# A change to a kernel

A Trainium2 kernel in raw Bass. Each change is traced through the code before it is run; then its result is given, and at the end why.

## The inputs

From the reference program:

~~~python
kernel_name = 'mk_adaln_attn_ffn_d2_seqx_r4_b45e8d'
~~~

The reference program's inputs, by name, type and shape:

~~~text
x: float32 [4, 512, 256]
cond_64: float32 [4, 64]
fside_16xSxS_0: float32 [16, 512, 512]
mask_BxS_bf1: bool [4, 512]
mask_BxS_bk0: bool [4, 512]
L0_cond_g_norm: float32 [256]
L0_cond_Wq: float32 [256, 1024]
L0_cond_Wkv: float32 [256, 128]
L0_cond_q_scale: float32 [64]
L0_cond_k_scale: float32 [64]
L0_cond_null_attn_bias: float32 [16]
L0_cond_w0: float32 [1, 256]
L0_cond_b0: float32 [256]
L0_cond_g0: float32 [256]
L0_cond_w1: float32 [256, 256]
L0_cond_b1: float32 [256]
L0_cond_g1: float32 [256]
L0_cond_w2: float32 [256, 16]
L0_cond_b2: float32 [16]
L0_cond_Wout: float32 [1024, 256]
L0_cond_g_out: float32 [256]
L0_attn_wq: float32 [256, 256]
L0_attn_wk: float32 [256, 256]
L0_attn_wv: float32 [256, 256]
L0_attn_wo: float32 [256, 256]
L0_cond2_wt: float32 [8, 256]
L0_cond2_wg: float32 [8, 64]
L0_cond2_w_gate: float32 [8, 256, 128]
L0_cond2_w_up: float32 [8, 256, 128]
L0_cond2_w_down: float32 [8, 128, 256]
L0_cond2_sw_gate: float32 [256, 256]
L0_cond2_sw_up: float32 [256, 256]
L0_cond2_sw_down: float32 [256, 256]
L0_ffn_w1_w: float32 [1024, 256]
L0_ffn_w1_s: float32 [1024]
L0_ffn_w2_w: float32 [1024, 256]
L0_ffn_w2_s: float32 [1024]
L0_ffn_h1_w: float32 [1024, 1024]
L0_ffn_h1_s: float32 [1024]
L0_ffn_h2_w: float32 [1024, 1024]
L0_ffn_h2_s: float32 [1024]
L0_ffn_w3_w: float32 [256, 1024]
L0_ffn_w3_s: float32 [256]
L1_cond_g_in: float32 [256]
L1_cond_null_attn_bias: float32 [16]
L1_cond_Wq: float32 [256, 1024]
L1_cond_Wkv: float32 [256, 128]
L1_cond_Wo: float32 [1024, 256]
L1_cond_g_out: float32 [256]
L1_attn_wq: float32 [256, 256]
L1_attn_bq: float32 [256]
L1_attn_wk: float32 [256, 256]
L1_attn_bk: float32 [256]
L1_attn_wv: float32 [256, 256]
L1_attn_bv: float32 [256]
L1_attn_wo: float32 [256, 256]
L1_attn_bo: float32 [256]
L1_cond2_wt: float32 [8, 256]
L1_cond2_wg: float32 [8, 64]
L1_cond2_w_gate: float32 [8, 256, 128]
L1_cond2_w_up: float32 [8, 256, 128]
L1_cond2_w_down: float32 [8, 128, 256]
L1_cond2_sw_gate: float32 [256, 256]
L1_cond2_sw_up: float32 [256, 256]
L1_cond2_sw_down: float32 [256, 256]
L1_ffn_attention_mask: float32 [4, 1, 1024, 1024]
L1_ffn_position_ids: int32 [4, 1024]
L1_ffn_router_w: float32 [256, 1]
L1_ffn_router_b: float32 [1]
L1_ffn_wq: float32 [256, 256]
L1_ffn_wk: float32 [256, 256]
L1_ffn_wv: float32 [256, 256]
L1_ffn_wo: float32 [256, 256]
L1_ffn_w1: float32 [256, 1024]
L1_ffn_w2: float32 [1024, 256]
L1_ffn_ln1: float32 [256]
L1_ffn_ln2: float32 [256]
~~~

## The kernel

This version passes the check below. Parts that the changes do not touch are left out, as marked.

~~~python
from contextlib import ExitStack
import numpy as np
import concourse.bass as bass
from concourse import mybir
ALU = mybir.AluOpType
ACT = mybir.ActivationFunctionType
AX = mybir.AxisListType
F32 = mybir.dt.float32
BF16 = mybir.dt.bfloat16
U8 = mybir.dt.uint8
F32R = mybir.dt.float32r
I32 = mybir.dt.int32
U32 = mybir.dt.uint32
P = 128
B = 4
S = 512
NT = S // P
D = 256
DC = D // P
# ... lines 20 to 22 left out
MC = INNER // P
# ... lines 24 to 57 left out
    def emptied(self, item):
        return self.free[self.at[item][0]]
    def take(self, engine, item):
        k, turn = self.at[item]
        engine.wait_ge(self.full[k], turn + 1)
        return self.banks[k]
# ... lines 64 to 71 left out
        ins = dve.bn_stats(st[:, t, :], src(t))
    link(ins)
    for t in range(tiles):
        ins = dve.bn_aggr(mv[:, t, :], st[:, t, :])
# ... lines 76 to 80 left out
SET = MC // SETS
def quarters(x):
    return x.rearrange("p t (j c) -> p t j c", j=4)
def cond_tiles(nc, ctx, layer):
    sb = lambda n, s, d=F32: ctx.enter_context(nc.sbuf_tensor(f"ca{layer}_" + n, s, d))
    if layer == 0:
        w = {"wq": sb("wq", [P, DC, INNER]), "wkv": sb("wkv", [P, DC, 2 * DH]), "wo": sb("wo", [P, MC, D])}
    else:
        room = sb("room", [P, 3 * NX * D])
        gate, up, down = (room[:, n * NX * D:(n + 1) * NX * D] for n in range(3))
        cut = lambda x, lo, n, rows: x[:, lo:lo + n].rearrange("p (r k) -> p r k", r=rows)
# ... lines 92 to 145 left out
        ins = dve.tensor_reduce(w["wn"][:, c, :].rearrange("p (j c) -> p j c", j=4)[:, :, 2 * s:2 * s + 2],
                                prod[:, 512 * s:512 * s + 512].rearrange("p (j e d) -> p j e d", j=4, d=DH), AX.X, ALU.add)
# ... lines 148 to 152 left out
    def take(which, *shape):
        n, o = int(np.prod(shape)), used[which]
        used[which] += n
        x = spare[which][:, o:o + n]
        return x if len(shape) == 1 else x.rearrange("p (a b) -> p a b", b=shape[1])
    r = {"h": take(0, NP, D), "hT": take(0, DC, NPOS), "pos": take(0, NP)}
    r.update({n: take(0, D) for n in ("w0", "b0", "g0", "b1", "g1")})
    r.update(w1=take(1, DC, D), w2=take(1, DC, H), tab=take(1, NPOS)[0:H], b2=take(1, 1)[0:H])
# ... lines 161 to 171 left out
def cond_attention(nc, env, w, layer, later=None, gated=None):
    L0 = layer == 0
    X, PS, ident, a, hTs = env["X"], env["PS"], env["ident"], env["dram"], env["hTs"]
    U = MC * NT
    N = B * U
    with ExitStack() as ctx:
        sb = lambda n, s, d=F32: ctx.enter_context(nc.sbuf_tensor(f"cb{layer}_" + n, s, d))
# ... lines 179 to 186 left out
        QT = (gated["room"] if L0 else sb("QT0", [P, MC, S]), sb("QT1", [P, MC, S]))
# ... lines 188 to 193 left out
        if L0:
            sc = sb("sc", [P, 3, 2, S])
            toep, sq, nr = sb("toep", [P, H, S]), sb("sq", [P, SET, S]), sb("nr", [P, S])
# ... lines 197 to 213 left out
        def first(v):
# ... lines 215 to 492 left out
        def vector_program(dve):
# ... lines 494 to 575 left out
            def biased(v):
# ... lines 577 to 580 left out
                for e in range(2):
                    k = place(2 * m + e)
                    dve.tensor_tensor_reduce(out=biases(v, e), in0=PS[:, 2 * (v % 2) + e, 0:n], in1=biases(v, e),
                                             scale=-1.0, scalar=sneg[:, b % 2, t, k:k + 1], op0=ALU.add, op1=ALU.min,
# ... lines 585 to 880 left out
        def scalar_program(act):
            def queries(b, m):
# ... lines 883 to 887 left out
                act.activation(sq[:, m % SET, :], PS[:, bank, :], ACT.Square).then_inc(sm["ca_sq"], 1)
                act.activation(QT[b % 2][:, m, :], PS[:, bank, :], ACT.Copy).then_inc(ring.emptied(("q", b, m)), 1)
            def key_root(b):
                act.wait_ge(sm["ca_ks"], b + 1)
                act.activation(ks[:, :], ks[:, :], ACT.Sqrt).then_inc(sm["ca_krt"], 1)
# ... lines 893 to 918 left out
            def null_exponential(b):
                act.wait_ge(sm["ca_pd"], b + 1)
                act.activation(pn[:, :, :], pn[:, :, :], ACT.Exp).then_inc(sm["ca_pn"], 1)
# ... lines 922 to 929 left out
            def out_root(b):
                act.wait_ge(sm["ca_ovar"], b + 1)
                act.activation(ove[:, :], ove[:, :], ACT.Sqrt).then_inc(sm["ca_ostd"], 1)
            def turn_x(b, c):
                bank = ring.take(act, ("x", b, c))
                act.activation(xnT(b, c), PS[:, bank, :], ACT.Copy,
                               scale=w["g_in"][:, c:c + 1]).then_inc(ring.emptied(("x", b, c)), 1)
            if not L0:
                turn_x(0, 1)
                act.wait_ge(sm["ca_var"], 1)
                act.activation(ve[:, (B - 1) * NT:], ve[:, (B - 1) * NT:], ACT.Sqrt).then_inc(sm["ca_std"], 1)
            def hidden_root(layer):
                act.wait_ge(sm["rp_var"], layer + 1)
                act.activation(r["ve"], r["ve"], ACT.Sqrt).then_inc(sm["rp_std"], 1)
            def hidden_units(layer):
                for t in range(NP):
                    act.wait_ge(sm["rp_norm"], layer * NP + t + 1)
                    act.activation(r["h"][:, t, :], r["h"][:, t, :], ACT.Silu,
                                   scale=r["rstd"][:, t:t + 1]).then_inc(sm["rp_silu"], 1)
# ... lines 949 to 952 left out
            if L0:
# ... lines 954 to 956 left out
                act.activation(r["xve"][:, 0:NT], r["xve"][:, 0:NT], ACT.Sqrt).then_inc(sm["xs_std"], 1)
                move_hidden(0)
                act.wait_ge(sm["cw_sum"], 1)
                act.activation(w["sc"][:, 2:3], w["sc"][:, 1:2], ACT.Sqrt).then_inc(sm["cw_root"], 1)
# ... lines 961 to 970 left out
                for m in range(SET, MC):
                    queries(0, m)
                    if m == MC - 2:
                        act.wait_ge(sm["xs_var"], 2)
                        act.activation(r["xve"][:, NT:2 * NT], r["xve"][:, NT:2 * NT], ACT.Sqrt).then_inc(sm["xs_std"], 1)
                act.wait_ge(sm["xs_var"], 3)
                act.activation(r["xve"][:, 2 * NT:], r["xve"][:, 2 * NT:], ACT.Sqrt).then_inc(sm["xs_std"], 1)
# ... lines 978 to 1017 left out
            for t in range(NT):
                project_out(B - 1, t)
                act.wait_ge(sm["ca_ovar"], B + t)
                act.activation(ove[:, t:t + 1], ove[:, t:t + 1], ACT.Sqrt).then_inc(sm["ca_ostd"], 1)
            bank = ring.take(act, ("h", B - 1, 1))
            act.activation(hTs[:, (B - 1) * DC + 1, :], PS[:, bank, :], ACT.Copy,
                           scale=w["g_out"][:, 1:2]).then_inc(ring.emptied(("h", B - 1, 1)), 1)
# ... lines 1025 to 1091 left out
HC = 4
# ... lines 1093 to 1095 left out
def gated_tiles(nc, ctx):
    sb = lambda n, s, d=F32: ctx.enter_context(nc.sbuf_tensor("ga_" + n, s, d))
    room = sb("room", [P, MC, S])
# ... lines 1099 to 1133 left out
def gated_attention(nc, env, w):
    X, PS, ident, hTs = env["X"], env["PS"], env["ident"], env["hTs"]
    UNITS = 2 * NT
    LAST = UNITS * GROUPS
    with ExitStack() as ctx:
        sb = lambda n, s, d=F32: ctx.enter_context(nc.sbuf_tensor("gb_" + n, s, d))
# ... lines 1140 to 1164 left out
        def tensor_program(pe):
# ... lines 1166 to 1320 left out
            def turn_factors(c):
# ... lines 1322 to 1325 left out
                ins.then_inc(ring.filled(("R", c)), 1)
# ... lines 1327 to 1390 left out
        def vector_program(dve):
# ... lines 1392 to 1488 left out
            def outputs(c):
                dve.wait_ge(sm["gt_O"], c + 1)
                ring.wait_emptied(dve, ("R", c))
# ... lines 1492 to 1534 left out
        def scalar_program(act):
# ... lines 1536 to 1568 left out
            def shifted(n):
                act.wait_ge(sm["gt_a"], n + 1)
                act.activation(aa[:, n % 3], aa[:, n % 3], ACT.Exp).then_inc(sm["gt_ae"], 1)
            def probabilities(n, i):
# ... lines 1573 to 1577 left out
                for e in range(2):
                    act.wait_ge(sm["gt_T"], 2 * (UNITS * n + i) + e + 1)
                    act.activation(pt[:, n % 2, g + e, t, :], PS[:, bank + e, :], ACT.Exp).then_inc(sm["gt_E"], 1)
# ... lines 1581 to 1585 left out
            def turn_factors(c):
# ... lines 1587 to 1589 left out
                act.activation(RS[:, :], PS[:, bank, :], ACT.Copy).then_inc(ring.emptied(("R", c)), 1)
# ... lines 1591 to 1617 left out
        def pool_program(pool):
# ... lines 1619 to 1663 left out
            def factors(n):
                c, o = n // 2, n % 2
                pool.wait_ge(sm["gt_aw"], n + 1)
                if c >= 2 and o == 0:
                    ring.wait_filled(pool, ("R", c - 2))
# ... lines 1669 to 1715 left out
NX = NE + 2
G = 64
DF = 1024
FC = DF // P
def load_small(sp, a, small, sm):
    sp.dma_start(small["cond"][:, :], a["cond_columns"]).then_inc(sm["ex_small"], 16)
    sp.dma_start(small["first"][:, :], a["c_first"]).then_inc(sm["ex_small"], 16)
    for layer in range(2):
        pre = f"L{layer}_cond2_"
        sp.dma_start(small["wt"][layer][:, :, :], a[pre + "wt"].rearrange("(c p) e -> p c e", p=P)).then_inc(sm["ex_small"], 16)
        sp.dma_start(small["wg"][layer][:, :], a[pre + "wg"]).then_inc(sm["ex_small"], 16)
def ffn_tiles(nc, ctx):
    sb = lambda n, s, d=F32: ctx.enter_context(nc.sbuf_tensor("ff_" + n, s, d))
    w = {"w1": sb("w1", [P, DC, DF]), "w2": sb("w2", [P, DC, DF]), "h1": sb("h1", [P, FC, DF]), "h2": sb("h2", [P, FC, DF]),
         "w3": sb("w3", [P, FC, D]), "s3": sb("s3", [P, D])}
# ... lines 1731 to 1733 left out
def load_ffn(sp, a, w, sm):
    for n in ("w1", "w2", "h1", "h2"):
        sp.dma_start(w[n + "_s"][:, :], a[f"L0_ffn_{n}_s"]).then_inc(sm["ff_in"], 16)
    for n, sem in (("w1", "ff_in"), ("w2", "ff_in"), ("h1", "ff_h1in"), ("h2", "ff_h2in"), ("w3", "ff_w3in")):
# ... lines 1738 to 1741 left out
KH = FC // 2
KSEL = S // 8
R = KSEL - 1
# ... lines 1745 to 1750 left out
TILES = 2 * NJ + NE - 1
PAIRS = (TILES + 1) // 2
WROW = 3 * D
# ... lines 1754 to 1767 left out
        bank = self.banks[len(self.at) % len(self.banks)]
# ... lines 1769 to 1776 left out
    def emptied(self, item):
        return self.sm[f"b_free{self.at[item][0]}"]
    def wait_filled(self, engine, item):
        bank, turn = self.at[item]
        engine.wait_ge(self.sm[f"b_full{bank}"], turn + 1)
    def wait_emptied(self, engine, item):
        bank, turn = self.at[item]
        engine.wait_ge(self.sm[f"b_free{bank}"], turn + 1)
    def take(self, engine, item):
        self.wait_filled(engine, item)
        return self.at[item][0]
# ... lines 1788 to 1803 left out
def first_experts(nc, env, later):
    X, PS, ident, a, small = env["X"], env["PS"], env["ident"], env["dram"], env["small"]
    with ExitStack() as ctx:
        sb = lambda n, s, d=F32: ctx.enter_context(nc.sbuf_tensor("eb0_" + n, s, d))
# ... lines 1808 to 1810 left out
        room = later["room"]
# ... lines 1812 to 1818 left out
        g1, g2, sa, ot = sb("g1", [P, FC, S]), sb("g2", [P, FC, S]), sb("sa", [P, 2, S]), sb("ot", [P, 2, D])
# ... lines 1820 to 1825 left out
        warm = sb("warm", [P, 2])
        column_at = sb("column_at", [P, TILES])
        cut = Cutter(flat(wf["h2"][:, :, :]))
# ... lines 1829 to 1833 left out
        cut = Cutter(const)
        tri32, iota, steps, tri8, own, column = cut(P), cut(P), cut(NJ), cut(NE, NE), cut(1), cut(2 * NJ)
        cut = Cutter(flat(sa[:, :, :]))
        slots, prod, over, before = cut(NJ, NE), cut(2, NJ, NE), cut(NE, NJ), cut(NE, NE)
# ... lines 1838 to 1840 left out
        cut = Cutter(flat(ot[:, :, :])[0:1])
# ... lines 1842 to 1845 left out
        cut = Cutter(flat(g1[:, :, :]))
# ... lines 1847 to 1867 left out
        with nc.Block() as block:
            def tensor_program(pe):
# ... lines 1870 to 1990 left out
                def hidden(b):
                    turned_y.wait_emptied(pe, (b, 0))
                    turned_y.wait_emptied(pe, (b, 1))
                    for m in range(FC):
                        for ring, name in ((gates, "w1"), (ups, "w2")):
                            bank = ring.put(pe, (name, b, m))
                            for c in range(DC):
                                ins = pe.matmul(PS[:, bank, :], wf[name][:, c, m * P:m * P + P], yT[:, c, :], start=(c == 0),
                                                stop=(c == DC - 1))
                            ins.then_inc(ring.filled((name, b, m)), 1)
# ... lines 2001 to 2035 left out
                def strassen(b, step):
                    turn = 2 * (2 * b + step - 1)
                    for x in range(2):
# ... lines 2039 to 2042 left out
                        for j in range(2):
                            if step == 1:
                                ups.wait_emptied(pe, ("w2", b, 2 * j + 1))
# ... lines 2046 to 2069 left out
                        for j in range(2):
                            if step == 1:
                                ups.wait_emptied(pe, ("w2", b, KH + 2 * j + 1))
# ... lines 2073 to 2145 left out
            def vector_program(dve):
                link, stats = Chain(dve, sm["mo_chain"]), Chain(dve, sm["cs_chain"])
                first = small["first"][:, :].unsqueeze(1).to_broadcast([P, NJ, NE])
# ... lines 2149 to 2210 left out
                def hot_tiles():
                    dve.tensor_tensor(Hq, iota[:, 0:TILES].unsqueeze(1).to_broadcast([P, 2 * NJ, TILES]),
                                      hi[:, :].unsqueeze(2).to_broadcast([P, 2 * NJ, TILES]), ALU.is_equal).then_inc(sm["mo_tile_hot"], 1)
# ... lines 2214 to 2281 left out
                def gated_half(m, half):
                    item = lambda name: (name, 0, m) if half else (name, "half", m)
                    bank = ups.take(dve, item("w2"))
                    gates.wait_emptied(dve, item("w1"))
                    dve.scalar_tensor_tensor(out=g1[:, m, half * HS:half * HS + HS], in0=PS[:, bank, 0:HS],
                                             scalar=wf["w2_s"][:, m:m + 1], in1=sa[:, m % 2, 0:HS], op0=ALU.mult,
                                             op1=ALU.mult).then_inc(ups.emptied(item("w2")), 1)
# ... lines 2289 to 2293 left out
                def gated_rows(b, m):
                    bank = ups.take(dve, ("w2", b, m))
                    gates.wait_emptied(dve, ("w1", b, m))
                    dve.scalar_tensor_tensor(out=g1[:, m, :], in0=PS[:, bank, :], scalar=wf["w2_s"][:, m:m + 1],
                                             in1=sa[:, m % 2, :], op0=ALU.mult, op1=ALU.mult).then_inc(ups.emptied(("w2", b, m)), 1)
# ... lines 2299 to 2301 left out
                def first_sums(b, step, j):
                    B_, part = halves(step, j)
                    n = group(b, 1, j)
                    if step == 1:
                        ups.wait_emptied(dve, ("w2", b, KH + 2 * j + 1))
# ... lines 2307 to 2413 left out
                dve.tensor_copy(cb, small["cond"][:, :].unsqueeze(2).to_broadcast([G, B, P])).then_inc(sm["mo_cond"], 1)
# ... lines 2415 to 2491 left out
            def scalar_program(act):
# ... lines 2493 to 2536 left out
                def silu_half(m, half):
                    item = lambda name, k: (name, 0, k) if half else (name, "half", k)
                    bank = gates.take(act, item("w1", m))
                    if m >= 2:
                        ups.wait_emptied(act, item("w2", m - 2))
                    elif half:
                        ups.wait_emptied(act, ("w2", "half", FC - 2 + m))
                    act.activation(sa[:, m % 2, 0:HS], PS[:, bank, 0:HS], ACT.Silu, scale=wf["w1_s"][:, m:m + 1])\
                       .then_inc(gates.emptied(item("w1", m)), 1)
# ... lines 2546 to 2548 left out
                def silu(b, m):
                    bank = gates.take(act, ("w1", b, m))
                    if m >= 2:
                        ups.wait_emptied(act, ("w2", b, m - 2))
                    act.activation(sa[:, m % 2, :], PS[:, bank, :], ACT.Silu, scale=wf["w1_s"][:, m:m + 1])\
                       .then_inc(gates.emptied(("w1", b, m)), 1)
                def gelus(step, x, i, half, values):
                    for m in range(2):
                        tile = KH * i + 2 * x + m
                        ins = act.activation((g2 if step == 1 else g1)[:, tile, HS * half:HS * half + HS],
                                             values[:, m * HS:m * HS + HS], ACT.Gelu,
                                             scale=wf[f"h{step}_s"][:, tile:tile + 1])
                    return ins
                def strassen(b, step):
                    for x in range(2):
                        n = group(b, step, x)
                        bank = gates.take(act, ("P1", n))
                        if step == 1:
                            ups.wait_emptied(act, ("w2", b, FC - 2 + x))
# ... lines 2568 to 2587 left out
                act.activation(lg, lg, ACT.Exp).then_inc(sm["mo_exp"], 1)
# ... lines 2589 to 2625 left out
                act.activation(done, done, ACT.Sqrt).then_inc(sm["cs_std"], 1)
# ... lines 2627 to 2719 left out
GB = B // 2
GJ = GB * NT
# ... lines 2722 to 2727 left out
def second_experts(nc, env, wr, sel, out):
    X, PS, ident, a, small, dyn = env["X"], env["PS"], env["ident"], env["dram"], env["small"], env["gathers"]
    with ExitStack() as ctx:
        sb = lambda n, s, d=F32: ctx.enter_context(nc.sbuf_tensor("eb1_" + n, s, d))
        sm = Sems(ctx, nc, SECOND_SEMS + BANK_SEMS + CHOICE_SEMS)
        x_rows, y_rows = env["x_rows"], env["y_rows"]
        room = sb("room", [P, NX * WROW])
        routed = room[:, 0:NE * WROW].rearrange("p (e c n) -> p e c n", c=3, n=D)
        shared = Cutter(room[:, NE * WROW:NX * WROW])
        sw = {"gate": shared(DC, 2, EW), "up": shared(DC, 2, EW), "down": shared(2, D)}
        xs, ms, ST, Y, rest = sel["xs"], sel["ms"], sel["ST"], sel["Y"], sel["rest"]
        xT, yT = sb("xT", [P, GB, DC, S]), sb("yT", [P, DC, S])
        xT2 = flat(sel["ST"][:, :, :]).rearrange("p (b c k) -> p b c k", b=GB, c=DC)
        x_of = lambda b: xT[:, b] if b < GB else xT2[:, b - GB]
# ... lines 2742 to 2747 left out
        lg, sc, pri, sc2 = (sb(n, [P, NJ, NE]) for n in ("lg", "sc", "pri", "sc2"))
        s12 = sb("s12", [P, 2, NJ, NE])
        mx, su, m1, m2, pm, rw = (sb(n, [P, NJ]) for n in ("mx", "su", "m1", "m2", "pm", "rw"))
# ... lines 2751 to 2757 stand in the diff
        L, Hq, Hd = cut(2 * NJ, P, dtype=BF16), cut(2 * NJ, TILES, dtype=BF16), cut(2 * NJ, 2, TILES, dtype=BF16)
        assert cut.used <= 2 * YG * D
        tri, ones = sb("tri", [P, P], BF16), sb("ones", [P, P], BF16)
        ZJ = 2 * NT
        A0, A1, A2 = (sb(n, [P, ZJ + NJ, NE], BF16) for n in ("A0", "A1", "A2"))
        passed, tile_of = sb("passed", [1, TILES, NE - 1]), sb("tile_of", [1, TILES])
        s1, s2 = s12[:, 0], s12[:, 1]
        M, pi = sb("M", [P, S]), sb("pi", [P, B, NT], I32)
        numbers, index = sb("numbers", [P, B * NT]), sb("index", [P, GB], U32)
        rrep, wb, junk = sb("rrep", [P, DC, P]), sb("wb", [P, S]), sb("junk", [P, 2, S])
        own = junk[:, 0, :].rearrange("p (t k) -> p t k", k=P)
        cut = Cutter(flat(junk[:, :, :]))
        slots, prod, over, before = cut(NJ, NE), cut(2, NJ, NE), cut(NE, NJ), cut(NE, NE)
# ... lines 2771 to 2784 stand in the diff
        sT = cut(H, R)
        cut = Cutter(xq[:, :, :, :, :].rearrange("p a b c d -> p (a b c d)"))
        x1, oT, o = cut(GB, D), cut(DC, P), cut(D)
        part = lambda h: slice(KSEL * h, KSEL * h + KSEL)
        pair = lambda i: range(min(2, TILES - 2 * i))
        xg_turn = lambda k: len(range(k % XG, TILES, XG)) + k // XG + 1
# ... lines 2791 to 2794 left out
        gates, ups, back, late = (Turns(sm, uses, k) for k in ((2, 3), (4, 5), (0, 1), (0, 1, 2, 3, 4, 5, 6, 7)))
        wide = lambda v: v[:, :].unsqueeze(2).to_broadcast([P, NJ, NE])
        with nc.Block() as block:
            def tensor_program(pe):
# ... lines 2799 to 2805 left out
                def cond_logits():
                    bank = logit.put(pe, "cond")
                    pe.wait_ge(sm["mo_cond"], 1)
                    for b in range(B):
                        ins = pe.matmul(PS[:, bank, b * NE:b * NE + NE], cb[:, b, :], small["wg"][1][:, :], start=True, stop=True)
                    ins.then_inc(logit.filled("cond"), 1)
                def logits(b):
# ... lines 2813 to 2815 left out
                    for t in range(NT):
                        for c in range(DC):
                            ins = pe.matmul(PS[:, bank, t * NE:t * NE + NE], x_of(b)[:, c, t * P:t * P + P],
                                            small["wt"][1][:, c, :], start=(c == 0), stop=(c == DC - 1))
# ... lines 2820 to 2908 left out
                def chosen_rows(q):
                    bank = late.put(pe, ("xs", q))
                    pe.wait_ge(sm["rc_S"], GB * q + GB)
# ... lines 2912 to 2919 left out
                def mask_columns(q):
                    bank = late.put(pe, ("A", q))
                    pe.wait_ge(sm["rc_mask"], 16 * (q + 1))
                    for kt in range(NT):
                        ins = pe.transpose(PS[:, bank, kt * P:kt * P + P], M[:, kt * P:kt * P + P], ident)
                    ins.then_inc(late.filled(("A", q)), 1)
# ... lines 2926 to 2938 left out
                def turn_normed(q, k):
                    bank = late.put(pe, ("T", q, k))
                    pe.wait_ge(sm["rb_hn"], NORMS[q, k] + 1)
                    for c in range(DC):
                        ins = pe.transpose(PS[:, bank, c * P:c * P + P], hn[:, k, c * P:c * P + P], ident)
                    if k == 0:
                        if q == 0:
                            pe.wait_ge(wr["loaded"]["rw_in"], 16 * 15)
                        late.wait_emptied(pe, ("xs", q))
                        for h in range(GB):
                            ins = pe.matmul(PS[:, bank, D + h:D + h + 1], wr["last"][:, h, :], xs[:, q, D:D + 1], start=True,
                                            stop=True)
                    ins.then_inc(late.filled(("T", q, k)), 1)
# ... lines 2952 to 2975 left out
                def token_scores(q, pair):
                    groups = (2 * pair, 2 * pair + 1)
                    banks = [late.put(pe, ("S", q, gg)) for gg in groups]
                    if pair == 0:
                        for k in range(2):
                            late.wait_emptied(pe, ("qkT", q, k))
                    for ch in range(HC):
                        for gg, bank in zip(groups, banks):
                            rows = slice(32 * gg, 32 * gg + 32)
                            for h in range(GB):
                                ins = pe.matmul(PS[part(h), bank, ch * R:ch * R + R], qkT[rows, 0, ch, part(h)],
                                                qkT[rows, 1, ch, KSEL * h:KSEL * h + R], start=True, stop=True,
                                                tile_position=(32 * gg, KSEL * h))
                            if ch == HC - 1:
                                ins.then_inc(late.filled(("S", q, gg)), 1)
                def turn_probabilities(q):
                    for j in range(HC):
                        bank = late.put(pe, ("pT", q, j))
                        if j == 0:
                            pe.wait_ge(sm["rb_exp"], q + 1)
                        for i in range(HC):
                            ins = pe.transpose(PS[0:R, bank, i * P:i * P + P], sT[:, HC * j + i, :], ident)
                        ins.then_inc(late.filled(("pT", q, j)), 1)
                def mix_values(q):
                    bank = late.put(pe, ("av", q))
                    late.wait_emptied(pe, ("v", q))
                    if q == 0:
                        pe.wait_ge(sm["rb_zero"], 1)
                    for i in range(H):
                        if i % HC == 0:
                            late.wait_emptied(pe, ("pT", q, i // HC))
                        n = HC * (i % HC) + i // HC
                        for h in range(GB):
                            ins = pe.matmul(PS[part(h), bank, n * AV:n * AV + AV], pT[:, i, part(h)], V[:, h, n, :], start=True,
                                            stop=True, tile_position=(0, KSEL * h))
                    ins.then_inc(late.filled(("av", q)), 1)
                def turn_mixed(q):
                    bank = late.put(pe, ("oT", q))
                    late.wait_emptied(pe, ("av", q))
                    for c in range(DC):
                        ins = pe.transpose(PS[:, bank, c * P:c * P + P], o[:, c * P:c * P + P], ident)
                    ins.then_inc(late.filled(("oT", q)), 1)
                def token_out(q):
                    bank = late.put(pe, ("wo", q))
                    late.wait_emptied(pe, ("oT", q))
                    for c in range(DC):
                        ins = pe.matmul(PS[:, bank, 0:D], oT[:, c, :], wr["wo"][:, c, :], start=(c == 0), stop=(c == DC - 1))
                    ins.then_inc(late.filled(("wo", q)), 1)
                def hidden(q, k):
                    bank = late.put(pe, ("h1", q, k))
                    if k == 0:
                        late.wait_emptied(pe, ("T", q, 1))
# ... lines 3028 to 3034 stand in the diff
                    bank = late.put(pe, ("h2", q))
# ... lines 3036 to 3042 stand in the diff
                    rows = slice(KSEL * h, KSEL * h + R)
                    for half in range(2):
                        bank = late.put(pe, ("sc", b, half))
# ... lines 3046 to 3101 left out
                turn_normed(0, 0)
# ... lines 3103 to 3107 left out
                mask_columns(0)
                chosen_mask(0)
                token_scores(0, 0)
                token_scores(0, 1)
                token_weights(3)
# ... lines 3113 to 3139 stand in the diff
                processed(1)
                back_to_rows(2)
                back_to_rows(3)
            def vector_program(dve):
                link, choose, tok = Chain(dve, sm["mo_chain"]), Chain(dve, sm["rc_chain"]), Chain(dve, sm["rb_chain"])
                first = small["first"][:, :].unsqueeze(1).to_broadcast([P, NJ, NE])
# ... lines 3146 to 3164 left out
                def pick(scores, top, chosen):
                    link(dve.tensor_reduce(top[:, :], scores, AX.X, ALU.max))
                    link(dve.tensor_tensor(pri[:, :, :], scores, wide(top), ALU.is_equal))
                    link(dve.tensor_tensor(pri[:, :, :], pri[:, :, :], first, ALU.mult))
# ... lines 3169 to 3207 left out
                def hot_tiles():
                    dve.tensor_tensor(Hq, iota[:, 0:TILES].unsqueeze(1).to_broadcast([P, 2 * NJ, TILES]),
                                      hi[:, :].unsqueeze(2).to_broadcast([P, 2 * NJ, TILES]), ALU.is_equal).then_inc(sm["mo_tile_hot"], 1)
# ... lines 3211 to 3302 left out
                def angles():
                    dve.wait_ge(sm["rc_pos"], 16 * B)
                    dve.wait_ge(wr["loaded"]["rw_in"], 16 * 15)
                    dve.tensor_copy(rrep[:, :, :], wr["router"][:, :].unsqueeze(2).to_broadcast([P, DC, P])).then_inc(sm["rc_rep"], 1)
                    tok(dve.tensor_copy(posf[:, :], pi[:, :, :].rearrange("p b t -> p (b t)")))
                    tok(dve.tensor_tensor(f[:, :, :], posf[:, :].unsqueeze(2).to_broadcast([P, B * NT, HD]),
                                          wr["inv"][:, :].unsqueeze(1).to_broadcast([P, B * NT, HD]), ALU.mult))
# ... lines 3310 to 3322 left out
                def rms(q, k):
                    rows_of = xs[:, q, 0:D] if k == 0 else x1[:, q, :]
                    i = NORMS[q, k]
                    tok(dve.tensor_tensor_reduce(out=sq[:, :], in0=rows_of, in1=rows_of, scale=1.0, scalar=0.0,
                                                 op0=ALU.mult, op1=ALU.add, accum_out=ss[:, i:i + 1]))
                    dve.tensor_scalar(ss[:, i:i + 1], ss[:, i:i + 1], 1 / D, 1e-6, ALU.mult, ALU.add).then_inc(sm["rb_ss"], 1)
                def normed(q, k):
# ... lines 3330 to 3333 left out
                    dve.tensor_scalar(hn[:, k, :], rows_of, rr[:, i:i + 1], None, ALU.mult).then_inc(sm["rb_hn"], 1)
                def turn_normed(q, k):
                    item = ("T", q, k)
                    bank = late.take(dve, item)
                    if k == 0:
                        j = GB * q * NT
                        dve.tensor_tensor(rest[:, j:j + GJ].rearrange("p (h t) -> p h t", h=GB),
# ... lines 3341 to 3347 stand in the diff
                    item = ("qk", q)
                    bank = late.take(dve, item)
                    both = PS[:, bank, :].rearrange("p (h e d) -> p h e d", e=2, d=HD)
# ... lines 3351 to 3362 left out
                def token_scores(q):
                    for gg in range(HC):
                        item = ("S", q, gg)
                        bank = late.take(dve, item)
                        if gg == 0:
                            late.wait_emptied(dve, ("ms", q))
                        dve.scalar_tensor_tensor(out=sT[:, HC * gg:HC * gg + HC, :],
                                                 in0=PS[:, bank, 0:HC * R].rearrange("p (h r) -> p h r", r=R), scalar=0.25,
                                                 in1=ms[:, q, :].unsqueeze(1).to_broadcast([P, HC, R]), op0=ALU.mult,
                                                 op1=ALU.add).then_inc(late.emptied(item), 1)
                    late.wait_emptied(dve, item)
# ... lines 3374 to 3379 stand in the diff
                    inside = PS[:, bank, 0:H * AV].rearrange("p (h d) -> p h d", d=AV)
                    tok(dve.reciprocal(rden[:, :], inside[:, :, AD]))
                    dve.tensor_tensor(o[:, :].rearrange("p (h d) -> p h d", d=AD), inside[:, :, 0:AD],
                                      rden[:, :].unsqueeze(2).to_broadcast([P, H, AD]),
                                      ALU.mult).then_inc(late.emptied(item), 1)
                def token_out(q):
                    item = ("wo", q)
                    bank = late.take(dve, item)
                    dve.tensor_tensor(x1[:, q, :], PS[:, bank, 0:D], xs[:, q, 0:D],
                                      ALU.add).then_inc(late.emptied(item), 1)
                    late.wait_emptied(dve, item)
                def processed(q):
                    item = ("h2", q)
                    bank = late.take(dve, item)
                    dve.tensor_tensor(x2[:, :], PS[:, bank, 0:D], x1[:, q, :], ALU.add).then_inc(late.emptied(item), 1)
                    late.wait_emptied(dve, item)
                    dve.tensor_scalar(pc[:, :], x2[:, :], xs[:, q, D:D + 1], None, ALU.mult).then_inc(sm["rb_proc"], 1)
                def kept_rows(b):
                    for t in range(b * NT, b * NT + NT):
                        ins = dve.scalar_tensor_tensor(out=Y[:, t, 0:D], in0=Y[:, t, 0:D], scalar=rest[:, t:t + 1],
                                                       in1=X[:, t, :], op0=ALU.mult, op1=ALU.add)
                    tok(ins)
# ... lines 3402 to 3413 left out
                dve.tensor_copy(cb[:, :, :], small["cond"][:, :].unsqueeze(2).to_broadcast([G, B, P])).then_inc(sm["mo_cond"], 1)
# ... lines 3415 to 3475 left out
                turn_normed(0, 0)
# ... lines 3477 to 3488 left out
                token_scores(0)
                chosen_rows(1)
                rms(1, 0)
# ... lines 3492 to 3513 stand in the diff
                back_to_rows(2)
                back_to_rows(3)
            def scalar_program(act):
# ... lines 3517 to 3519 left out
                def exponential():
                    act.wait_ge(sm["mo_ready"], 1)
                    act.activation(lg[:, :, :], lg[:, :, :], ACT.Exp).then_inc(sm["mo_exp"], 1)
                def gate_copy(b, e):
# ... lines 3524 to 3527 left out
                    if b < GB:
                        act.activation(lk[:, e, :], PS[:, bank, :], ACT.Copy, scale=0.01)
                        ins = act.activation(gs[:, e, :], PS[:, bank, :], ACT.Relu, scale=0.99)
# ... lines 3531 to 3546 left out
                def copy_pair_gate(i):
# ... lines 3548 to 3551 left out
                    else:
                        ups.wait_emptied(act, ("up", GB - 1, 1))
# ... lines 3554 to 3567 left out
                def mask_columns(q):
                    item = ("A", q)
                    bank = late.take(act, item)
                    act.activation(A[:, :, :], PS[:, bank, :].rearrange("p (t r) -> p t r", t=NT),
                                   ACT.Copy).then_inc(late.emptied(item), 1)
# ... lines 3573 to 3576 left out
                def chosen_mask(q):
                    item = ("ms", q)
                    bank = late.take(act, item)
                    act.activation(ms[:, q, :], PS[:, bank, 0:R], ACT.Copy).then_inc(late.emptied(item), 1)
# ... lines 3581 to 3584 left out
                def root(q, k):
                    i = NORMS[q, k]
                    act.wait_ge(sm["rb_ss"], i + 1)
                    act.activation(ss[:, i:i + 1], ss[:, i:i + 1], ACT.Sqrt).then_inc(sm["rb_std"], 1)
                def token_values(q):
                    item = ("v", q)
                    bank = late.take(act, item)
                    act.activation(V[:, :, :, 0:AD].rearrange("p b h d -> p (b h) d"),
                                   PS[0:R, bank, :].rearrange("p (h d) -> p h d", d=AD),
# ... lines 3594 to 3598 left out
                        act.activation(qkT[:, k, :, :].rearrange("p c r -> p (c r)"), PS[:, bank, :],
                                       ACT.Copy).then_inc(late.emptied(item), 1)
                def token_exponential(q):
# ... lines 3602 to 3608 stand in the diff
                                       ACT.Copy).then_inc(late.emptied(item), 1)
                def turn_mixed(q):
                    item = ("oT", q)
# ... lines 3612 to 3625 stand in the diff
                gate_copy(0, 0)
                copy_x(3, 0)
                gate_copy(0, 1)
# ... lines 3629 to 3644 left out
                copy_shared(2)
                gate_copy(3, 0)
                copy_y(0)
# ... lines 3648 to 3653 stand in the diff
                token_values(0)
                copy_y(3)
                turn_queries(0)
                mask_columns(0)
                chosen_mask(0)
# ... lines 3659 to 3676 stand in the diff
                def leaky(b, e):
                    gates.wait_emptied(pool, ("gate", b, e))
                    pool.tensor_tensor(lk[:, e, :], lk[:, e, :], gs[:, e, :], ALU.add).then_inc(sm["mo_lk"], 1)
# ... lines 3680 to 3700 left out
                pool.tensor_tensor(Hd[:, :, 1, :], Hq, column.unsqueeze(2).to_broadcast([P, 2 * NJ, TILES]),
# ... lines 3702 to 3704 left out
                for k in range(TILES):
# ... lines 3706 to 3709 left out
                    if k == TILES // 2:
# ... lines 3711 to 3759 left out
    sb = lambda n, s, d=F32: ctx.enter_context(nc.sbuf_tensor("cc_" + n, s, d))
# ... lines 3761 to 3778 left out
def chunked_attention(nc, env, w):
    X, PS, ident, hTs = env["X"], env["PS"], env["ident"], env["hTs"]
    N = B * NT
    VW = 32
    with ExitStack() as ctx:
        sb = lambda n, s, d=F32: ctx.enter_context(nc.sbuf_tensor("cd_" + n, s, d))
# ... lines 3785 to 3799 left out
        with nc.Block() as block:
            @block.tensor
            def _(pe):
# ... lines 3803 to 3883 left out
                def finish(s):
# ... lines 3885 to 3889 left out
                    ins.then_inc(mixed.filled(("R", s)), 1)
# ... lines 3891 to 3963 left out
            def _(dve):
# ... lines 3965 to 4022 left out
                def finish(s):
# ... lines 4024 to 4028 left out
                    dve.tensor_tensor(ot, inside[:, :, 0:AD], rden[:, :].unsqueeze(2).to_broadcast([P, H, AD]),
                                      ALU.mult).then_inc(mixed.emptied(("R", s)), 1)
                    mixed.wait_emptied(dve, ("R", s))
# ... lines 4032 to 4103 left out
            def _(act):
# ... lines 4105 to 4110 left out
                def chunk_exponential(b):
                    act.wait_ge(sm["cc_isub"], b + 1)
                    act.activation(si[:, :, :, :], si[:, :, :, :], ACT.Exp).then_inc(sm["cc_iexp"], 1)
                def exponential(s):
                    act.wait_ge(sm["cc_sub"], s + 1)
                    act.activation(pr[:, s % 2], sc[:, s % 2], ACT.Exp).then_inc(sm["cc_exp"], 1)
# ... lines 4117 to 4148 left out
    sb = lambda n, s, d=F32: ctx.enter_context(nc.sbuf_tensor("rw_" + n, s, d))
    w = {n: sb(n, [P, DC, D]) for n in ("wq", "wk", "wv", "wo")}
    w.update(w1=sb("w1", [P, DC, DF]), w2=sb("w2", [P, FC, D]), ln1=sb("ln1", [P, DC]), ln2=sb("ln2", [P, DC]),
             router=sb("router", [P, DC]), router_b=sb("router_b", [P, 1]), ones=sb("ones", [P, S]),
             before=sb("before", [P, NT, S]), ranks=sb("ranks", [P, KSEL]), inv=sb("inv", [P, HD]),
             last=sb("last", [P, 2, P]))
# ... lines 4155 to 4176 left out
def program(nc, a, out):
    with ExitStack() as ctx:
        sb = lambda n, s, d=F32: ctx.enter_context(nc.sbuf_tensor(n, s, d))
        env = {"dram": a, "loads": Sems(ctx, nc, "rw_in kw_in gw_in ex_small"), "gathers": Sems(ctx, nc, GATHER_SEMS)}
        env["PS"] = ctx.enter_context(nc.psum_tensor("PS", [P, 8, 512], F32))
        env["X"] = sb("X", [P, B * NT, D])
        env["rel"] = nc.dram_tensor("rel_table", [H, NPOS], F32).ap()
        env["x_rows"] = nc.dram_tensor("x_rows", [TOKENS, D], F32).ap()
        env["y_rows"] = nc.dram_tensor("y_rows", [TILES * P, D], F32).ap()
        cI, cCm = sb("ident", [P, P]), sb("causal", [P, P])
        env.update(ident=cI[:, :], head_of=sb("head_of", [P, SETS, 32]), causal=cCm[:, :])
        env["small"] = {"cond": sb("ex_cond", [G, B]), "first": sb("ex_first", [P, NE]),
                        "wt": [sb(f"ex_wt{layer}", [P, DC, NE]) for layer in range(2)],
                        "wg": [sb(f"ex_wg{layer}", [G, NE]) for layer in range(2)]}
        with ExitStack() as hctx:
            env["hTs"] = hctx.enter_context(nc.sbuf_tensor("hTs", [P, B * DC, S], F32))
# ... lines 4193 to 4197 left out
        with ExitStack() as hctx:
            w = cond_tiles(nc, hctx, 1)
            first_experts(nc, env, w)
            env["hTs"] = hctx.enter_context(nc.sbuf_tensor("hTs1", [P, B * DC, S], F32))
# ... lines 4202 to 4204 left out
        with ExitStack() as lctx:
# ... lines 4206 to 4208 left out
            wr = routed_weights(nc, env, lctx)
# ... lines 4210 to 4296 left out
~~~

## The check

Each version is built for the chip and then run in the instruction-level simulator with its race detector on. The run must end, and the outputs must be finite and agree with the reference within bounds. A version can fail by a data race, a semaphore race, a deadlock, NaN or inf, wrong values, a read of memory that it has not written, or a refusal by the build. The simulator fills memory that was never written with NaN and refuses most reads of bytes that still belong to an earlier tile.

## Change 1, to the kernel above

~~~diff
--- before.py
+++ after.py
@@ -2751,7 +2751,7 @@
         w12, nt, base = sb("w12", [P, 2, NJ]), sb("nt", [P, NE]), sb("base", [P, NE])
         slot, hi, lo = (sb(n, [P, 2 * NJ]) for n in ("slot", "hi", "lo"))
         tile_at, row_at, slot_at = sb("tile_at", [1, TILES], I32), sb("row_at", [P, TILES], U32), sb("slot_at", [P, 2 * NJ], U32)
-        column_at, warm = sb("column_at", [P, TILES]), sb("warm", [P, 1])
+        column_at, warm = sb("column_at", [P, TILES]), sb("warm", [P, 4])
         cut = Cutter(const[:, :])
         tri32, iota, steps, tri8, own_row, column = cut(P), cut(P), cut(NJ), cut(NE, NE), cut(1), cut(2 * NJ)
         cut = Cutter(flat(yg[:, :, :]))
@@ -2771,14 +2771,14 @@
         above, eq, rank, wc = (sb(n, [P, NT]) for n in ("above", "eq", "rank", "wc"))
         hots, A = sb("hots", [P, GB, NT, P]), sb("A", [P, NT, P])
         posf, f, n, r, rc = sb("posf", [P, B * NT]), *(sb(k, [P, B * NT, HD]) for k in ("f", "n", "r", "rc"))
-        sq, hn, hnT = sb("sq", [P, D]), sb("hn", [P, 2, D]), sb("hnT", [P, 2, DC, P])
+        sq, hn, hnT = sb("sq", [P, D]), sb("hn", [P, 2, D]), sb("hnT", [P, 1 + GB, DC, P])
         ss, rr = sb("ss", [P, B]), sb("rr", [P, B])
         ta, tb = sb("ta", [P, 2, 2 * H, HD]), sb("tb", [P, 2, 2 * H, HD])
         qp, V = sb("qp", [P, 2 * H, 32]), sb("V", [R, GB, H, AV])
         mxs, pT, rden = sb("mxs", [P, H]), sb("pT", [R, H, P]), sb("rden", [P, H])
         x2, pc = sq, sb("pc", [P, D])
         cut = Cutter(flat(xT[:, 0]))
-        g = cut(FC, P)
+        g2 = (cut(FC, P), room[:, 0:FC * P].rearrange("p (m r) -> p m r", r=P))
         cut = Cutter(flat(xT[:, 1]))
         qkT = cut(2, HC, P)
         cut = Cutter(ys[:, :, :, :].rearrange("p a b c -> p (a b c)"))
@@ -3028,7 +3028,7 @@
                     for i in range(KH):
                         m = KH * k + i
                         for c in range(DC):
-                            ins = pe.matmul(PS[:, bank, i * P:i * P + P], wr["w1"][:, c, m * P:m * P + P], hnT[:, 1, c, :],
+                            ins = pe.matmul(PS[:, bank, i * P:i * P + P], wr["w1"][:, c, m * P:m * P + P], hnT[:, 1 + q, c, :],
                                             start=(c == 0), stop=(c == DC - 1))
                     ins.then_inc(late.filled(("h1", q, k)), 1)
                 def processed(q):
@@ -3036,7 +3036,7 @@
                     for m in range(FC):
                         if m % KH == 0:
                             late.wait_emptied(pe, ("h1", q, m // KH))
-                        ins = pe.matmul(PS[:, bank, 0:D], g[:, m, :], wr["w2"][:, m, :], start=(m == 0), stop=(m == FC - 1))
+                        ins = pe.matmul(PS[:, bank, 0:D], g2[q][:, m, :], wr["w2"][:, m, :], start=(m == 0), stop=(m == FC - 1))
                     ins.then_inc(late.filled(("h2", q)), 1)
                 def back_to_rows(b):
                     q, h = b // GB, b % GB
@@ -3113,27 +3113,27 @@
                 chosen_rows(1)
                 turn_choice(1)
                 turn_normed(1, 0)
-                turn_probabilities(0)
                 queries_keys(1)
                 mask_columns(1)
-                mix_values(0)
+                turn_probabilities(0)
                 turn_queries(1)
                 chosen_mask(1)
+                token_scores(1, 0)
+                token_scores(1, 1)
+                mix_values(0)
                 token_values(1)
                 turn_mixed(0)
-                token_scores(1, 0)
-                token_scores(1, 1)
+                turn_probabilities(1)
                 token_out(0)
-                turn_probabilities(1)
+                mix_values(1)
+                turn_mixed(1)
                 turn_normed(0, 1)
-                mix_values(1)
+                token_out(1)
                 hidden(0, 0)
-                turn_mixed(1)
+                turn_normed(1, 1)
                 hidden(0, 1)
-                token_out(1)
+                hidden(1, 0)
                 processed(0)
-                turn_normed(1, 1)
-                hidden(1, 0)
                 hidden(1, 1)
                 back_to_rows(0)
                 back_to_rows(1)
@@ -3341,7 +3341,7 @@
                                           Y[:, j:j + GJ, D].rearrange("p (h t) -> p h t", h=GB),
                                           PS[:, bank, D:D + GB].unsqueeze(2).to_broadcast([P, GB, NT]), ALU.is_le)
                     for c in range(DC):
-                        ins = dve.tensor_scalar(hnT[:, k, c, :], PS[:, bank, c * P:c * P + P],
+                        ins = dve.tensor_scalar(hnT[:, 1 + q if k else 0, c, :], PS[:, bank, c * P:c * P + P],
                                                 wr["ln2" if k else "ln1"][:, c:c + 1], None, ALU.mult)
                     ins.then_inc(late.emptied(item), 1)
                 def rope(q):
@@ -3374,6 +3374,12 @@
                     tok(dve.tensor_reduce(mxs[:, :], sT[:, :, :], AX.X, ALU.max))
                     dve.tensor_tensor(sT[:, :, :], sT[:, :, :], mxs[:, :].unsqueeze(2).to_broadcast([P, H, R]),
                                       ALU.subtract).then_inc(sm["rb_sub"], 1)
+                def turn_probabilities(q):
+                    for j in (2, 3):
+                        item = ("pT", q, j)
+                        bank = late.take(dve, item)
+                        dve.tensor_copy(pT[:, HC * j:HC * j + HC, :].rearrange("p h r -> p (h r)"),
+                                        PS[0:R, bank, :]).then_inc(late.emptied(item), 1)
                 def mix_values(q):
                     item = ("av", q)
                     bank = late.take(dve, item)
@@ -3492,22 +3498,24 @@
                 normed(1, 0)
                 turn_normed(1, 0)
                 rope(1)
+                turn_probabilities(0)
+                kept_rows(0)
+                token_scores(1)
                 mix_values(0)
-                token_scores(1)
+                turn_probabilities(1)
                 token_out(0)
                 rms(0, 1)
+                mix_values(1)
                 normed(0, 1)
                 turn_normed(0, 1)
-                kept_rows(0)
-                mix_values(1)
-                kept_rows(1)
                 token_out(1)
                 rms(1, 1)
-                processed(0)
                 normed(1, 1)
                 turn_normed(1, 1)
+                kept_rows(1)
                 kept_rows(2)
                 kept_rows(3)
+                processed(0)
                 back_to_rows(0)
                 back_to_rows(1)
                 processed(1)
@@ -3602,7 +3610,7 @@
                     act.wait_ge(sm["rb_sub"], q + 1)
                     act.activation(sT[:, :, :], sT[:, :, :], ACT.Exp).then_inc(sm["rb_exp"], 1)
                 def turn_probabilities(q):
-                    for j in range(HC):
+                    for j in (0, 1):
                         item = ("pT", q, j)
                         bank = late.take(act, item)
                         act.activation(pT[:, HC * j:HC * j + HC, :].rearrange("p h r -> p (h r)"), PS[0:R, bank, :],
@@ -3612,14 +3620,16 @@
                     bank = late.take(act, item)
                     act.activation(oT[:, :, :].rearrange("p c r -> p (c r)"), PS[:, bank, 0:D],
                                    ACT.Copy).then_inc(late.emptied(item), 1)
+                def ready(k, function):
+                    act.activation(warm[:, k:k + 1], small["first"][:, 0:1], function, scale=0.0)
                 def hidden(q):
                     for k in range(2):
                         item = ("h1", q, k)
                         bank = late.take(act, item)
-                        act.activation(g[:, KH * k:KH * k + KH, :].rearrange("p m r -> p (m r)"), PS[:, bank, :],
+                        act.activation(g2[q][:, KH * k:KH * k + KH, :].rearrange("p m r -> p (m r)"), PS[:, bank, :],
                                        ACT.Gelu_apprx_tanh).then_inc(late.emptied(item), 1)
                 act.wait_ge(env["loads"]["ex_small"], 16 * 6)
-                act.activation(warm[:, :], small["first"][:, 0:1], ACT.Exp, scale=0.0)
+                act.activation(warm[:, 0:1], small["first"][:, 0:1], ACT.Exp, scale=0.0)
                 copy_x(0, 0)
                 copy_x(1, 0)
                 copy_x(2, 0)
@@ -3648,6 +3658,7 @@
                 gate_copy(3, 1)
                 copy_shared(3)
                 copy_y(1)
+                ready(1, ACT.Sqrt)
                 turn_choice(0)
                 copy_y(2)
                 root(0, 0)
@@ -3659,18 +3670,20 @@
                 turn_choice(1)
                 root(1, 0)
                 token_exponential(0)
+                mask_columns(1)
                 turn_probabilities(0)
-                mask_columns(1)
                 turn_queries(1)
                 chosen_mask(1)
+                token_exponential(1)
                 token_values(1)
                 turn_mixed(0)
-                token_exponential(1)
                 turn_probabilities(1)
+                ready(2, ACT.Sqrt)
                 root(0, 1)
                 turn_mixed(1)
+                root(1, 1)
+                ready(3, ACT.Gelu_apprx_tanh)
                 hidden(0)
-                root(1, 1)
                 hidden(1)
             def pool_program(pool):
                 table = a["L1_ffn_attention_mask"].rearrange("r (h k) -> (r h) k", k=S)
~~~

### Trace

1. The hunks in order.
 - `warm` grows from [P, 1] to [P, 4], 12 bytes per partition.
 - `hnT` grows from [P, 2, DC, P] to [P, 1 + GB, DC, P], 1024 bytes per partition. `g` becomes `g2`: `xT[:, 0]` for q=0, `room[:, 0:1024]` for q=1.
 - PE `hidden` reads `hnT[:, 1 + q]`, and PE `processed` reads `g2[q]`.
 - The PE call order of the tail changes, so the `late` banks rotate differently.
 - DVE `turn_normed` writes `hnT[:, 1 + q if k else 0]`.
 - A new DVE `turn_probabilities` empties ("pT", q, 2) and ("pT", q, 3).
 - The DVE tail is reordered, and `kept_rows(0)` moves earlier.
 - ACT `turn_probabilities` keeps j=0,1. A new `ready` writes `warm[:, k]`. ACT `hidden` writes `g2[q]`. The ACT tail is reordered.

2. Shapes. GB = B // 2 = 2, so `hnT` has slots 0, 1, 2. The index parses as `(1 + q) if k else 0`, which gives 0 for k=0 and 1 or 2 for k=1. FC = 8, so `room[:, 0:FC * P]` is 1024 columns and becomes [P, 8, 128], the shape of `cut(FC, P)`. The growth is 1036 bytes per partition. The total cannot be formed because other tiles are left out, so a space refusal stays a small residual risk.

3. Does `g2[1]` overwrite live expert weights? `routed = room[:, 0:NE * WROW]` with WROW = 768, so 1024 columns touch experts 0 and 1. The printed views of `room` are the routed weights and `shared`. The expert matmul lines are left out. By data flow, the `copy_y` stage needs expert outputs, and ACT `hidden(1)` runs only after `late.take(act, ("h1", 1, k))`. That fill comes from a PE instruction many calls after the expert stage, and the Trainium skill's TensorE page says matmuls start and finish in program order. The weight loads precede the matmuls that use them. Both halves k=0,1 write 4×128 columns, so PE reads all 1024 after `late.wait_emptied(pe, ("h1", q, m // KH))`. No conflict appears in the printed lines.

4. PE puts from `turn_normed(1, 0)`, numbered: 1 T10, 2 qk1, 3 A1, 4–7 pT0, 8–9 qkT1, 10 ms1, 11–14 S1, 15 av0, 16 v1, 17 oT0, 18–21 pT1, 22 wo0, 23 av1, 24 oT1, 25 T01, 26 wo1, 27 h1(0,0), 28 T11, 29 h1(0,1), 30 h1(1,0), 31 h2(0), 32 h1(1,1), then the `sc` items with h2(1) among them. One item each is assumed for the left-out bodies, two for `turn_queries`. With eight banks, put n needs item n−8 emptied.

5. Can the ring deadlock?
 - Put 11 needs A1 from ACT, which now does `mask_columns(1)` before `turn_probabilities(0)`, matching PE.
 - Puts 12, 13 need pT0 j=0,1 from ACT. Puts 14, 15 need j=2,3 from DVE, which does them straight after `rope(1)` and before `token_scores(1)`.
 - Puts 16–18 need qkT1 and ms1, which ACT empties before it waits in `token_exponential(1)`.
 - Puts 19–22 need S1, emptied in DVE `token_scores(1)`.
 - Put 24 needs v1, and 25 needs oT0. Puts 26–29 need pT1, emptied by ACT and DVE.
 - Put 30 needs wo0, 31 av1, 32 oT1, then T01 and wo1.
 No put waits on something later in its own chain.

6. Cross-engine waits. ACT `token_exponential(1)` needs `rb_sub` 2, from DVE `token_scores(1)`, which needs S1 (PE 11–14) and ms1 (ACT, earlier). PE `turn_probabilities(1)` needs `rb_exp` 2, and nothing between it and S1 needs a later ACT call: `mix_values(0)` needs v0 and pT0, and `turn_mixed(0)` needs av0 from DVE. DVE `mix_values(1)` now stands before `normed(0, 1)`. PE reaches av1 at 23, before `turn_normed(0, 1)`, needing oT0 and pT1 only. ACT `root(1, 1)` before `hidden(0)` needs `rms(1, 1)`, hence wo1 at PE 26, hence oT1, which ACT emptied one call earlier. The wait order resolves.

7. `sT` has one copy. Could DVE `token_scores(1)` overwrite it before PE turns q=0? DVE first takes ("pT", 0, 3), filled by the last of PE's sixteen transposes, so all reads are finished. ACT's exponential write precedes that through `rb_exp`. This closes it.

8. `pT` also has one copy. DVE `turn_probabilities(1)` follows `mix_values(0)`, which takes ("av", 0), incremented on the last value matmul. ACT writes j=0,1 after `turn_mixed(0)`, whose oT0 fill follows PE's wait for av0. PE's `late.wait_emptied(pe, ("pT", q, i // HC))` names each quarter, so both new writers are covered. The copy is PS[0:63] to [63, 512] fp32, legal for VectorE reading PSUM.

9. `V`: ACT `token_values(1)` takes v1, put and filled by PE after `mix_values(0)`, so the old reads have completed. `o`: DVE `mix_values(1)` rewrites it after `token_out(0)` took wo0, which PE fills after `turn_mixed(0)` read `o`. `oT`: ACT `turn_mixed(1)` waits for oT1, filled after PE's `token_out(0)`.

10. `qkT`: is it rewritten under readers? The q=1 writes follow the q=0 scores in PE order through the qkT1 fill, and `token_scores(1, 0)` waits for both `("qkT", 1, k)`.

11. `hn[:, 1]`: `normed(1, 1)` follows DVE `turn_normed(0, 1)`, which took T01. `hnT` slots 1 and 2 are now separate, so hidden(0,1) after `turn_normed(1, 1)` still reads q=0's values. With the old two-slot tile this order would have overwritten them; `1 + q` closes it. `hidden(1, 0)` waits for T11 emptied.

12. `x2` is `sq`: `processed(0)` now runs after `rms(1, 1)` as before, and no later `rms` follows. `pc` is read by back_to_rows(0), (1) before `processed(1)`, order unchanged. Norm order stays (0,0), (1,0), (0,1), (1,1) on DVE and ACT, so the `rb_ss` and `rb_std` counts hold.

13. `kept_rows(0)` moved up. It reads `rest[:, 0:4]`, written in `turn_normed(0, 0)`; that call's increment came long before and q=0's scores depend on it. It overwrites `Y[:, 0:4, 0:D]`; DVE has already done both `chosen_rows`, so PE's gathers from `Y` are past, as far as the printed order shows. Its last write passes through `tok` and `back_to_rows(0)` comes later.

14. `ready(k)` writes distinct columns 1, 2, 3 and reads `small["first"]`, loaded under the earlier `ex_small` wait. The input is scaled by 0, so Sqrt and Gelu give finite values, and nothing printed reads `warm`.

15. Semaphores: a bank's free count is raised sometimes by ACT and sometimes by DVE. Each next fill is behind a put that waits for the prior turn, so successive raises are ordered.

16. No fault was found. The riskiest new access is `g2[1]` over `room`, closed by `late.take(act, ("h1", 1, k))` behind PE's program order. The next is the split `pT`, closed by the per-quarter `wait_emptied`. What remains is the unseen space total and the left-out bodies. The forecast is a pass.

Verdict before the run: it passes the check (chance of passing: 83 in 100).

### Result

The version passed the check. It also gave the right result on a Trainium2 chip.

## Why change 1 passed

A near version failed with a data race:

~~~text
RaceCondition: Single-core race (core 0)
WRITE(eb1_hnT) without proper synchronization with prior op READ(eb1_hnT) which is PE instruction #7894, but this WRITE is only synchronized with PE instructions through #7887.
Prior Instruction I-27468 :  PE Matmult out=[dt.float32@PS_set+3968:[[4096, 128], [1, 128]]] in=[dt.float32@eb1_hnT_set+256:[[512, 128], [1, 128]], dt.float32@rw_w1_set+896:[[2048, 128], [1, 128]]] start_tensor_calc=True stop_tensor_calc=False tile_size=(128, 128) tile_position=(0, 0) 
[cut]
~~~

From that version to this one:

~~~diff
--- before.py
+++ after.py
@@ -2772,5 +2772,5 @@
         hots, A = sb("hots", [P, GB, NT, P]), sb("A", [P, NT, P])
         posf, f, n, r, rc = sb("posf", [P, B * NT]), *(sb(k, [P, B * NT, HD]) for k in ("f", "n", "r", "rc"))
-        sq, hn, hnT = sb("sq", [P, D]), sb("hn", [P, 2, D]), sb("hnT", [P, 2, DC, P])
+        sq, hn, hnT = sb("sq", [P, D]), sb("hn", [P, 2, D]), sb("hnT", [P, 1 + GB, DC, P])
         ss, rr = sb("ss", [P, B]), sb("rr", [P, B])
         ta, tb = sb("ta", [P, 2, 2 * H, HD]), sb("tb", [P, 2, 2 * H, HD])
@@ -3029,5 +3029,5 @@
                         m = KH * k + i
                         for c in range(DC):
-                            ins = pe.matmul(PS[:, bank, i * P:i * P + P], wr["w1"][:, c, m * P:m * P + P], hnT[:, 1, c, :],
+                            ins = pe.matmul(PS[:, bank, i * P:i * P + P], wr["w1"][:, c, m * P:m * P + P], hnT[:, 1 + q, c, :],
                                             start=(c == 0), stop=(c == DC - 1))
                     ins.then_inc(late.filled(("h1", q, k)), 1)
@@ -3342,5 +3342,5 @@
                                           PS[:, bank, D:D + GB].unsqueeze(2).to_broadcast([P, GB, NT]), ALU.is_le)
                     for c in range(DC):
-                        ins = dve.tensor_scalar(hnT[:, k, c, :], PS[:, bank, c * P:c * P + P],
+                        ins = dve.tensor_scalar(hnT[:, 1 + q if k else 0, c, :], PS[:, bank, c * P:c * P + P],
                                                 wr["ln2" if k else "ln1"][:, c:c + 1], None, ALU.mult)
                     ins.then_inc(late.emptied(item), 1)
~~~

The weakest place is `hnT`. The new PE order puts `turn_normed(1, 1)` between `hidden(0, 0)` and `hidden(0, 1)`, and DVE no longer takes ("h2", 0) through `processed(0)` before its own `turn_normed(1, 1)`. DVE's write therefore waits only for the ("T", 1, 1) fill, which PE issues before `hidden(0, 1)`. `hnT[:, 1 + q if k else 0, c, :]` on DVE and `hnT[:, 1 + q, c, :]` on PE give the two q values separate slots.

The near version lacks exactly those two indices and the third slot of `hnT`. Its message fits: `eb1_hnT_set+256` is slot 1, c=0; `rw_w1_set+896` is m=7; `PS_set+3968` is bank 7, column 384. That read is `hidden(0, 1)`, i=3, c=0. If #7887 is the last transpose of ("T", 1, 1), the seventh matmul after it is #7894, as named. The printed lines write `hnT` only in DVE `turn_normed`, and only its k=1 calls reach slot 1. `hidden(0, 0)` waits for the q=0 call, so the writer that the shown part of the message leaves unnamed is `turn_normed(1, 1)`.

The kernel before the change was safe with two slots: DVE took ("h2", 0) first, and PE fills that after both `hidden(0, ...)` calls. The rule comes from the code and the message: a wait on one fill does not cover PE reads issued after it.

The trace in hindsight. The forecast was right. Step 11 decided it: it named the overwrite that the near version shows and the `1 + q` index that prevents it.

Step 6 has one false phrase: av1 "needing oT0 and pT1 only". Put 23 reuses the bank of put 15, which is av0, and `mix_values(1)` also waits for ("v", 1) and ("pT", 1, ...). oT0 is put 17, whose bank put 25 reuses; PE waits for it one call earlier, in `token_out(0)`, so the false word is "only". The order still resolves.

Steps 3 and 13 rested on left-out expert and gather lines, step 4 on assumed put counts for the left-out bodies, and step 2 left the space total open. The simulator pass settles the space and shows no race or deadlock in that run; the chip run gave the right result.

To carry over. When a reorder moves a producer's PE fill ahead of PE reads of the buffer that its consumer rewrites, check whether the consumer's remaining waits reach the last of those reads; if not, add a wait that does, or give each item in flight its own slot, indexed alike by writer and reader.
